# Vector engine edge loop: window start offsets are loaded into registers in batches ahead of the window adds

A Trainium2 kernel in raw Bass, reviewed for correctness before it was run.

## The reference

~~~python
import numpy as np
import jax
import jax.numpy as jnp
def _softmax(x, axis=-1):
    return jax.nn.softmax(x, axis=axis)
def _gelu(x):
    return jax.nn.gelu(x, approximate=True)
def _silu(x):
    return jax.nn.silu(x)
def _sigmoid(x):
    return jax.nn.sigmoid(x)
def _layernorm(x, axis=-1, eps=1e-05):
    m = jnp.mean(x, axis=axis, keepdims=True)
    v = jnp.var(x, axis=axis, keepdims=True)
    return (x - m) / jnp.sqrt(v + eps)
def _scatter_add(tgt, idx, src, axis=0):
    return tgt.at[idx].add(src)
def _segment_sum(src, seg, n):
    return jax.ops.segment_sum(src, seg, n)
kernel_name = 'mk_gnn_resnorm_d2_gnn_r16_2f83c0'
def setup_inputs(seed: int=0):
    np.random.seed(seed)
    _w = jnp.asarray
    def _rec_inputs():
        import jax
        import jax.numpy as jnp
        _gk = jax.random.key(seed)
        x = -8.776e-05 + 1 * jax.random.normal(jax.random.fold_in(_gk, 1), (2500, 128), jnp.float32)
        _s = jax.random.randint(jax.random.fold_in(_gk, 2), (40000,), 0, 2500, jnp.int32)
        _d = jax.random.randint(jax.random.fold_in(_gk, 3), (40000,), 0, 2500, jnp.int32)
        _loop = jnp.arange(2500, dtype=jnp.int32)
        src = jnp.concatenate([_s, _d, _loop])
        dst = jnp.concatenate([_d, _s, _loop])
        _o = jnp.argsort(dst, stable=True)
        src = src[_o]
        dst = dst[_o]
        edge_attr_100 = 0.000154925 + 1.00009 * jax.random.normal(jax.random.fold_in(_gk, 12), (82500, 100), jnp.float32)
        edge_weight = jax.random.uniform(jax.random.fold_in(_gk, 14), (82500,), jnp.float32, 0.0, 0.999998)
        return (x, src, dst, edge_attr_100, edge_weight)
    x, src, dst, edge_attr_100, edge_weight = _rec_inputs()
    def _L0_gnn_setup():
        import jax, jax.numpy as jnp
        import numpy as np
        N = 2500
        E = 25000
        H = 128
        F = 128
        G = 100
        L = 6
        CUTOFF = 10.0
        PI = float(np.pi)
        LOG2 = float(np.log(2.0))
        def ssp(x):
            return jax.nn.softplus(x) - LOG2
        key = jax.random.key(seed)
        ks = jax.random.split(key, 14)
        s = 0.05
        return {'z': jax.random.normal(ks[0], (N, H), dtype=jnp.float32), 'edge_index': jax.random.randint(ks[1], (2, E), 0, N), 'edge_length': jax.random.uniform(ks[2], (E,), dtype=jnp.float32), 'edge_attr': jax.random.normal(ks[3], (E, G), dtype=jnp.float32), 'mlp_w1': jax.random.normal(ks[4], (L, G, F), dtype=jnp.float32) * s, 'mlp_b1': jnp.zeros((L, F), dtype=jnp.float32), 'mlp_w2': jax.random.normal(ks[5], (L, F, F), dtype=jnp.float32) * s, 'mlp_b2': jnp.zeros((L, F), dtype=jnp.float32), 'conv_w1': jax.random.normal(ks[6], (L, H, F), dtype=jnp.float32) * s, 'conv_w2': jax.random.normal(ks[7], (L, F, H), dtype=jnp.float32) * s, 'conv_b2': jnp.zeros((L, H), dtype=jnp.float32), 'lin_w': jax.random.normal(ks[8], (L, H, H), dtype=jnp.float32) * s, 'lin_b': jnp.zeros((L, H), dtype=jnp.float32)}
    _L0_gnn_all = _L0_gnn_setup()
    _L0_gnn_in = {k: v for k, v in _L0_gnn_all.items() if k in ('mlp_w1', 'mlp_b1', 'mlp_w2', 'mlp_b2', 'conv_w1', 'conv_w2', 'conv_b2', 'lin_w', 'lin_b')}
    del _L0_gnn_all
    def _L1_gnn_setup():
        import jax, jax.numpy as jnp
        import numpy as np
        N_NODES = 3125
        N_EDGES = 50000
        D = 128
        L = 3
        key = jax.random.key(seed)
        ks = jax.random.split(key, 8)
        h = jax.random.normal(ks[0], (N_NODES, D), dtype=jnp.float32)
        src = jax.random.randint(ks[1], (N_EDGES,), 0, N_NODES, dtype=jnp.int32)
        dst = jax.random.randint(ks[2], (N_EDGES,), 0, N_NODES, dtype=jnp.int32)
        w_scale = 0.05
        W1 = jax.random.normal(ks[3], (L, D, D), dtype=jnp.float32) * w_scale
        b1 = jnp.zeros((L, D), dtype=jnp.float32)
        W2 = jax.random.normal(ks[4], (L, D, D), dtype=jnp.float32) * w_scale
        b2 = jnp.zeros((L, D), dtype=jnp.float32)
        eps = jnp.zeros((L,), dtype=jnp.float32)
        return {'h': h, 'src': src, 'dst': dst, 'W1': W1, 'b1': b1, 'W2': W2, 'b2': b2, 'eps': eps}
    _L1_gnn_all = _L1_gnn_setup()
    _L1_gnn_in = {k: v for k, v in _L1_gnn_all.items() if k in ('W1', 'b1', 'W2', 'b2', 'eps')}
    del _L1_gnn_all
    return {'x': x, 'src': src, 'dst': dst, 'edge_attr_100': edge_attr_100, 'edge_weight': edge_weight, 'L0_gnn_mlp_w1': _L0_gnn_in['mlp_w1'], 'L0_gnn_mlp_b1': _L0_gnn_in['mlp_b1'], 'L0_gnn_mlp_w2': _L0_gnn_in['mlp_w2'], 'L0_gnn_mlp_b2': _L0_gnn_in['mlp_b2'], 'L0_gnn_conv_w1': _L0_gnn_in['conv_w1'], 'L0_gnn_conv_w2': _L0_gnn_in['conv_w2'], 'L0_gnn_conv_b2': _L0_gnn_in['conv_b2'], 'L0_gnn_lin_w': _L0_gnn_in['lin_w'], 'L0_gnn_lin_b': _L0_gnn_in['lin_b'], 'L1_gnn_W1': _L1_gnn_in['W1'], 'L1_gnn_b1': _L1_gnn_in['b1'], 'L1_gnn_W2': _L1_gnn_in['W2'], 'L1_gnn_b2': _L1_gnn_in['b2'], 'L1_gnn_eps': _L1_gnn_in['eps']}
def reference(x, src, dst, edge_attr_100, edge_weight, L0_gnn_mlp_w1, L0_gnn_mlp_b1, L0_gnn_mlp_w2, L0_gnn_mlp_b2, L0_gnn_conv_w1, L0_gnn_conv_w2, L0_gnn_conv_b2, L0_gnn_lin_w, L0_gnn_lin_b, L1_gnn_W1, L1_gnn_b1, L1_gnn_W2, L1_gnn_b2, L1_gnn_eps):
    import jax
    import jax.numpy as jnp
    def _L0_gnn_ref(z, edge_index, edge_length, edge_attr, mlp_w1, mlp_b1, mlp_w2, mlp_b2, conv_w1, conv_w2, conv_b2, lin_w, lin_b):
        import jax, jax.numpy as jnp
        import numpy as np
        N = 2500
        E = 25000
        H = 128
        F = 128
        G = 100
        L = 6
        CUTOFF = 10.0
        PI = float(np.pi)
        LOG2 = float(np.log(2.0))
        def ssp(x):
            return jax.nn.softplus(x) - LOG2
        src = edge_index[0]
        dst = edge_index[1]
        C = 0.5 * (jnp.cos(edge_length * PI / CUTOFF) + 1.0)
        C = C * (edge_length <= CUTOFF) * (edge_length >= 0.0)
        h = z
        for l in range(L):
            W = ssp(edge_attr @ mlp_w1[l] + mlp_b1[l]) @ mlp_w2[l] + mlp_b2[l]
            W = W * C[:, None]
            xf = h @ conv_w1[l]
            msg = xf[src] * W
            agg = jax.ops.segment_sum(msg, dst, num_segments=N)
            x2 = agg @ conv_w2[l] + conv_b2[l]
            h = h + (ssp(x2) @ lin_w[l] + lin_b[l])
        return h
    def _L1_gnn_ref(h, src, dst, W1, b1, W2, b2, eps):
        import jax, jax.numpy as jnp
        import numpy as np
        N_NODES = 3125
        N_EDGES = 50000
        D = 128
        L = 3
        n = h.shape[0]
        for l in range(W1.shape[0]):
            agg = jax.ops.segment_sum(h[src], dst, num_segments=n)
            z = (1.0 + eps[l]) * h + agg
            hid = jnp.maximum(z @ W1[l] + b1[l], 0.0)
            h = hid @ W2[l] + b2[l]
        return h
    edge_index = jnp.stack([src, dst])
    x = _layernorm(x + _L0_gnn_ref(x, edge_index, edge_weight, edge_attr_100, L0_gnn_mlp_w1, L0_gnn_mlp_b1, L0_gnn_mlp_w2, L0_gnn_mlp_b2, L0_gnn_conv_w1, L0_gnn_conv_w2, L0_gnn_conv_b2, L0_gnn_lin_w, L0_gnn_lin_b), axis=-1)
    x = _layernorm(x + _L1_gnn_ref(x, src, dst, L1_gnn_W1, L1_gnn_b1, L1_gnn_W2, L1_gnn_b2, L1_gnn_eps), axis=-1)
    return x
_drawn_inputs = setup_inputs
def setup_inputs(seed=0):
    import zlib
    import numpy as np
    out = dict(_drawn_inputs(seed))
    spreads = {'L0_gnn_mlp_b1': (0.0, 0.1),
     'L0_gnn_mlp_b2': (0.0, 0.1),
     'L0_gnn_conv_b2': (0.0, 0.1),
     'L0_gnn_lin_b': (0.0, 0.1),
     'L1_gnn_b1': (0.0, 0.1),
     'L1_gnn_b2': (0.0, 0.1),
     'L1_gnn_eps': (0.0, 0.1)}
    factors = {}
    for name, (base, spread) in spreads.items():
        noise = np.random.default_rng([zlib.crc32(name.encode()), seed]).standard_normal(out[name].shape)
        drawn = base * np.exp(spread * noise) if base else spread * noise
        out[name] = jnp.asarray(drawn.astype(out[name].dtype))
    for name, factor in factors.items():
        out[name] = (out[name] * factor).astype(out[name].dtype)
    return out
~~~

## The kernel before

This version passed the check below.

Parts that the change does not touch are left out, as marked.

~~~python
import concourse.bass as bass
from concourse import mybir
from contextlib import ExitStack
import math
P = 128
N = 2500
E = 82500
F = 128
G = 100
L0 = 6
L1 = 3
TPG = 4
GE = TPG * P
S = 6
U = 18
Q = U // S
NG = -(-E // GE)
NIT = NG // U
assert NG % U == 0 and U % S == 0
EP = NG * GE
LAST_TILES = -(-(E - (NG - 1) * GE) // P)
WIN = 32
KMAX = N // WIN + 1
CH = 512
NCH = -(-N // CH)
NP = NCH * CH
START_MAX = N
NCOL = N + WIN
NB = NP // P
HB = 2
BG = NG // (L0 * NIT)
BT = BG * TPG
ADD_LAG = 6
EARLY_AT = [((c + 1) * CH * NG // N + ADD_LAG) // U + 1 for c in range(NCH - 1)]
assert len(set(EARLY_AT)) == NCH - 1 and EARLY_AT[-1] < NIT
assert S % HB == 0 and U % HB == 0
assert BG * L0 * NIT == NG and BG == Q
COUNT_MAX = 255
LOW = P
CUTOFF = 10.0
LN2 = math.log(2.0)
XCLAMP = 40.0
LOG_MAX = 50.0
LN_EPS = 1e-5
EW_W1, EW_W2, EW_N = 0, F, 2 * F
ONES_ROW = 96
G1 = 112
NW_CW2, NW_LIN, NW_NEXT, NW_CB2, NW_LB, NW_N = 0, F, 2 * F, 3 * F, 3 * F + 1, 3 * F + 2
GW_W1, GW_W2, GW_B1, GW_B2, GW_EPS, GW_N = 0, F, 2 * F, 2 * F + 1, 2 * F + 2, 2 * F + 3
COUNT_STEP = [4, 4, 5, 6, 8, 9, 10, 11, 13, 13, 14, 15]
assert len(COUNT_STEP) == BT
def gnn_program(nc, xT_d, srcc_d, dst_d, plan_d, ew_d, attr_d, edge_w_d, b2_d, first_w_d, node_w_d, gin_w_d,
                ident_d, iota_d, out_d):
    f32, i32, bf16, i16 = mybir.dt.float32, mybir.dt.int32, mybir.dt.bfloat16, mybir.dt.int16
    ACT, ALU, AX = mybir.ActivationFunctionType, mybir.AluOpType, mybir.AxisListType
    RMAX = bass.bass_isa.ReduceOp.max
    table_d = [nc.dram_tensor(f"node_table{i}", [NP, F], f32, kind="Internal").ap() for i in range(2)]
    with ExitStack() as ctx:
        def sb(name, shape, dt=f32):
            return ctx.enter_context(nc.sbuf_tensor(name, shape, dt))
        def psum(name, n):
            return [ctx.enter_context(nc.psum_tensor(f"{name}{i}", [P, 512], f32)) for i in range(n)]
        def sem(name):
            return ctx.enter_context(nc.semaphore(name))
        def slot_sems(name, n=S):
            return [sem(f"{name}{i}") for i in range(n)]
        hT = sb("hT", [P, NP])
        aggT = sb("aggT", [P, NP])
# ... lines 69 to 88 left out
        base_f = sb("base_f", [P, NG])
        base_pad = sb("base_pad", [P, S + NG], i32)
        base_i = base_pad[:, S:S + NG]
        span_max = sb("span_max", [P, 1])
        span_i = sb("span_i", [P, 1], i32)
# ... lines 94 to 99 left out
        dst_i, src_part = dst_i.bitcast(i32), src_part.bitcast(i32)
        ends, ends_all, span = (scratch[:, (4 * TPG + 2 * i) * NG:(4 * TPG + min(2 * i + 2, 5)) * NG] for i in range(3))
        TABLES, ALL = (4 * TPG + 5) * NG, (NB + 1) * NCOL // 2
        CLEAR_ACT = TABLES + 2 * NP
        CLEAR_WAITING = CLEAR_ACT + 2400
        CLEAR_DVE = CLEAR_ACT + 7000
        CLEAR_POOL = CLEAR_DVE + 4800
# ... lines 107 to 109 left out
        SRC = 2 * NG * TPG
        src_low, src_pair = (half_parts[:, i * SRC:(i + 1) * SRC].bitcast(f32) for i in range(2))
        low_hot = half_parts[:, 2 * SRC:2 * SRC + 2 * LOW].rearrange("p (a n) -> p a n", a=2)
        pair_hot = half_parts[:, 2 * SRC + 2 * LOW:2 * (SRC + LOW + NB * WIN)].rearrange("p (a n) -> p a n", a=2)
        dst_hot = sb("dst_hot", [P, 2, TPG, WIN], bf16)
        ones_mat = sb("ones_mat", [P, P], bf16)
        rel_count = sb("rel_count", [P, BT])
# ... lines 117 to 127 left out
        cut_now = sb("cut_now", [P, U * TPG])
        win_now = sb("win_now", [P, WIN])
        xc = sb("xc", [P, 2, GE])
        first_w = xc[:, 1, 0:F]
# ... lines 132 to 135 left out
        lg = msg[:, 0:2, :]
        onehot = sb("onehot", [P, 3, HB * TPG, WIN])
        msg_flat = msg[:, :, :].rearrange("p b n -> p (b n)").bitcast(bf16)
        hi, mid, lo = parts = [hi_mid[:, 0, :], hi_mid[:, 1, :], msg_flat[:, 0:NP]]
        ps_h, ps_w, ps_a = (psum(name, 2) for name in ("ps_h", "ps_w", "ps_a"))
        ps_pair = ctx.enter_context(nc.psum_tensor("ps_pair", [P, 1024], f32))
        ps_t = [ps_pair[:, 0:512], ps_pair[:, 512:1024]]
        ps_c = ps_pair[:, 0:(NB + 1) * WIN]
        dst_in, first_in, plan_in, consts_in, consts_set = (sem(s) for s in
            ("dst_in", "first_in", "plan_in", "consts_in", "consts_set"))
# ... lines 146 to 181 left out
        def load_passes(eng):
            eng.wait_ge(ready, 1)
            return eng.value_load(passes[0:1, 0:1], min_val=1, max_val=KMAX)
        class Uses:
            def __init__(self, eng, n):
                self.eng, self.n, self.regs = eng, n, {}
            def ready(self, *uses):
                for u in uses:
                    self.value(u)
                return self
            def value(self, u, scale=1, prime=1):
                key = (u // S + prime, scale)
                if key not in self.regs:
                    self.regs[key] = self.eng.snap((self.n * Q + (key[0] + 1)) * scale)
                return self.regs[key]
            def wait(self, sems, u):
                self.eng.wait_ge(sems[u % S], self.value(u))
# ... lines 199 to 214 left out
        def half_steps(layer, step_a, sem_b, before=0):
            return ((0, slice(0, CH // 2), half_step, layer * HALF_COPIED + step_a),
                    (1, slice(CH // 2, CH), sem_b, layer * NCH + NCH + before))
        def tiles_at(i):
            return [q for q in range(BT) if COUNT_STEP[q] == i]
        def nodes_in(c):
            return min(CH, N - c * CH)
        def col(t, c):
            return t[:, c * CH:(c + 1) * CH]
        def load_early(eng, it, least=0):
            return eng.value_load(early_now[0:1, bass.ds(it, 1)], min_val=least, max_val=NCH - 1)
        def load_most_edges(eng):
            eng.wait_ge(counts_ready, 1)
            return eng.value_load(most_edges_i[0:1, 0:1], min_val=0, max_val=COUNT_MAX + 1)
        block = ctx.enter_context(nc.Block())
        @block.sync
        def _(sp):
# ... lines 232 to 238 left out
            def edge_weights(layer):
                sp.dma_start(edge_w[:, :], edge_w_d[bass.ds(layer, 1)].rearrange("a p t -> (a p) t")
                             ).then_inc(edge_w_in, 16)
                sp.dma_start(b2_row[:, :], b2_d[bass.ds(layer, 1)].rearrange("a p t -> (a p) t")
                             ).then_inc(edge_w_in, 16)
            sp.dma_start(node_w[:, :], node_w_d[0]).then_inc(node_w_in, 16)
            edge_weights(0)
            K = load_passes(sp)
            def edge_loads(layer):
                with sp.Fori(0, K) as k:
                    with sp.Fori(0, NIT) as it:
                        uses = Uses(sp, layer * (K * NIT) + k * NIT + it)
                        for u in range(U):
                            g = it * U + u
                            uses.wait(mm1_done, u - S)
                            sp.dma_start(attr[:, u % S, :], attr_d[bass.ds(g, 1)].rearrange("a p t -> (a p) t")
                                         ).then_inc(attr_in[u % S], 16)
            with sp.Fori(0, L0) as layer:
# ... lines 257 to 264 left out
            with sp.Fori(0, L1) as g:
                sp.wait_ge(gin_w_free, g + 1)
                sp.dma_start(gin_w[:, :], gin_w_d[bass.ds(g, 1)].rearrange("a p t -> (a p) t")
                             ).then_inc(gin_w_in, 16)
        @block.gpsimd
        def _(pool):
# ... lines 271 to 281 left out
            K = load_passes(pool)
            def gather(layer, tables, half):
# ... lines 284 to 286 left out
                with pool.Fori(0, K) as k:
                    for it in range(NIT):
                        uses = Uses(pool, layer * (K * NIT) + k * NIT + it)
                        for u in range(U):
# ... lines 291 to 293 left out
                            for t in range(TPG if g < NG - 1 else LAST_TILES):
                                pool.indirect_dma_start(
                                    out=rows[:, u % S, t * F:(t + 1) * F], out_offset=None, in_=table_d[half][:, :],
                                    in_offset=bass.IndirectOffsetOnAxis(ap=src_all[:, g * TPG + t:g * TPG + t + 1], axis=0),
                                ).then_inc(rows_in[u % S], 16)
            with pool.Fori(0, L0 // 2) as pair:
# ... lines 300 to 307 left out
        def _(pe):
# ... lines 309 to 321 left out
            K = load_passes(pe)
            def aggregate(uses, u, source):
                uses.wait(hot_done, u - u % HB)
                uses.wait(add_done, u - 2)
                for t in range(TPG):
                    mm = pe.matmul(ps_a[u % 2][:, 0:WIN], source[:, t * F:(t + 1) * F], onehot[:, u % U // HB % 3, u % HB * TPG + t, :],
                                   start=(t == 0), stop=(t == TPG - 1))
                mm.then_inc(agg_done[u % S], 1)
# ... lines 330 to 336 left out
            def aggregate_messages(uses, u):
# ... lines 338 to 340 left out
                for t in range(TPG):
                    mm = pe.matmul(ps_a[u % 2][:, 0:WIN], msg[:, u % 3, t * F:(t + 1) * F],
                                   onehot[:, u % U // HB % 3, u % HB * TPG + t, :], start=(t == 0), stop=(t == TPG - 1))
                mm.then_inc(agg_done[u % S], 1)
            def count_tile(uses, q):
                j, t = q // TPG, q % TPG
                uses.wait_count(tile_hot[t], j)
                if t == 0:
                    uses.wait_count(count_added, j - 1)
                for first in range(0, NB * WIN, 512):
                    end = min(first + 512, NB * WIN)
                    pe.matmul(ps_c[:, first:end], low_hot[:, q % 2, :], pair_hot[:, q % 2, first:end],
                              start=(t == 0), stop=(t == TPG - 1), skip_group_check=True)
                pe.matmul(ps_c[:, NB * WIN:(NB + 1) * WIN], ones_mat[:, :], dst_hot[:, j % 2, t, :],
# ... lines 355 to 483 left out
            def turn(g, c):
# ... lines 485 to 489 left out
                mm.then_inc(turned, 1)
            def sums(g, c, r, blocks):
                for b in blocks:
                    first, last = (r, b) == (0, 0), (r, b) == (2, NB - 1)
                    if c == 0 and b % (CH // P) == 0:
                        pe.wait_ge((hi_done, mid_done, lo_done)[r], g * NCH + b // (CH // P) + 1)
                    if first:
                        pe.wait_ge(agg_in, g * NCH + c + 1)
                    mm = pe.matmul(ps_t[c % 2][:, 0:nodes_in(c)], parts[r][:, b * P:(b + 1) * P],
                                   counts[:, b, c * CH:c * CH + nodes_in(c)], start=first, stop=last)
                    if last:
                        mm.then_inc(agg_sum, 1)
# ... lines 502 to 520 left out
            with pe.Else():
# ... lines 522 to 525 left out
                with pe.Fori(0, L1) as g:
                    early, late = range(0, NB - CH // P), range(NB - CH // P, NB)
                    sums(g, 0, 0, early)
                    pe.wait_ge(h_done, (g + L0) * NCH)
                    turn(g, NCH - 1)
                    sums(g, 0, 1, early)
                    sums(g, 0, 0, late)
                    sums(g, 0, 1, late)
                    sums(g, 0, 2, range(NB))
                    for c in range(1, NCH + 1):
                        if c < NCH:
                            sums(g, c, 0, range(NB))
                        if c == 1:
                            pe.wait_ge(gin_w_in, g * 16 + 16)
                        gin_prod1(g, c - 1)
                        if c < NCH:
                            sums(g, c, 1, range(NB))
                        gin_prod2(g, c - 1)
                        if c < NCH:
                            sums(g, c, 2, range(NB // 2))
                            pe.wait_ge(h_done, (g + L0) * NCH + c)
                            turn(g + 1, c - 1)
                            sums(g, c, 2, range(NB // 2, NB))
            layer_norm(1)
            for c in range(NCH):
# ... lines 551 to 558 left out
        def _(act):
# ... lines 560 to 563 left out
            def store(rows_of_chunk, c, copies, half):
                def to(table):
                    act.wait_ge(proj_copied, copies + 2)
                    act.dma_start(table_rows[table][bass.ds(c, 1)].rearrange("c p j f -> (c p) j f"),
                                  rows_of_chunk.rearrange("p (j f) -> p j f", f=F)).then_inc(table_in, 16)
                if isinstance(half, int):
# ... lines 570 to 589 left out
            K = load_passes(act)
# ... lines 591 to 604 left out
            with act.Fori(0, L0) as layer:
# ... lines 606 to 659 left out
                act.wait_ge(h_kept, layer * NCH + NCH + 1)
                act.dma_start(node_w[:, :], node_w_d[bass.ds(layer + 1, 1)].rearrange("a p t -> (a p) t")
                              ).then_inc(node_w_in, 16)
            act.wait_ge(table_in, (L0 + 1) * NCH * 16)
# ... lines 664 to 689 left out
            def keep_turned(g, c):
                act.wait_ge(turned, g * NCH + c + 1)
                if not isinstance(g, int):
                    act.wait_ge(lo_done, g * NCH + c + 1 - NCH)
                act.copy(stage[:, c, :], ps_a[c % 2][:, :]).then_inc(staged, 1)
            act.sem_inc(agg_in, 2)
            act.sem_inc(agg_sum, 1)
# ... lines 697 to 705 left out
            with act.Else():
                for c in range(NCH - 1):
                    keep_turned(0, c)
                with act.Fori(0, L1) as g:
                    for c in range(NCH + 1):
                        if c == NCH - 1:
                            act.wait_ge(turned, g * NCH + NCH)
                            act.copy(stage[:, c, :], ps_a[c % 2][:, :]).then_inc(staged, 1)
                        if c < NCH:
                            act.wait_ge(agg_sum, g * NCH + 1)
# ... lines 716 to 733 left out
            for c in range(NCH):
                act.wait_ge(out_prod, c + 1)
                act.copy(stage[:, c, :], ps_t[c % 2]).then_inc(out_copied, 1)
                act.wait_ge(out_copied, c + 1)
                full = min((N - c * CH) // P, CH // P)
                act.dma_start(out_d[c * CH:c * CH + full * P, :].rearrange("(j p) f -> p j f", p=P),
                              stage[:, c, 0:full * F].rearrange("p (j f) -> p j f", f=F)).then_inc(out_done, 16)
                rest = min(N - c * CH, CH) - full * P
                if rest:
                    act.dma_start(out_d[c * CH + full * P:N, :], stage[0:rest, c, full * F:(full + 1) * F]
# ... lines 744 to 746 left out
        def _(dve):
# ... lines 748 to 756 left out
            grouped = dst_f[:, :].rearrange("p (g t) -> p g t", t=TPG)
            dve.tensor_reduce(base_f[:, :], grouped, AX.X, ALU.min)
            dve.tensor_reduce(ends[:, 1, :], grouped, AX.X, ALU.max).then_inc(pre, 1)
            dve.wait_ge(pre, 2)
# ... lines 761 to 773 left out
            dve.wait_ge(pre, 7)
            dve.tensor_scalar(span_s[:, :], span_i[:, :], WIN.bit_length() - 1, None, ALU.arith_shift_right
                              ).then_inc(pre, 1)
            dve.wait_ge(pre, 8)
# ... lines 778 to 780 left out
            dve.wait_ge(consts_in, 16 * 3)
            dve.tensor_scalar(cut[:, :], len_raw, 0.0, CUTOFF, ALU.max, ALU.min).then_inc(pre, 1)
            dve.tensor_scalar(len_mask, len_raw, 0.0, None, ALU.is_ge).then_inc(pre, 1)
            dve.wait_ge(src_in, 16)
# ... lines 785 to 789 left out
                              ).then_inc(src_split, 1)
            dve.wait_ge(src_split, 3)
            dve.tensor_scalar(src_pair, src_part, float(WIN), 1.0, ALU.mult, ALU.add).then_inc(src_split, 1)
            dve.wait_ge(src_split, 4)
            dve.wait_ge(plan_in, 16)
            dve.tensor_tensor(plan[:, 0:NG], base_f[:, :], plan[:, 0:NG], ALU.subtract).then_inc(pre, 1)
            dve.tensor_scalar(sorted_dst[:, :], span_max[:, :], float(WIN), None, ALU.is_lt).then_inc(pre, 1)
            dve.wait_ge(pre, 13)
            dve.tensor_reduce(slack[:, :], plan[:, 0:NG], AX.X, ALU.min).then_inc(pre, 1)
            dve.wait_ge(pre, 14)
            dve.scalar_tensor_tensor(out=sorted_dst[:, :], in0=slack[:, :], scalar=0.0, in1=sorted_dst[:, :],
                                     op0=ALU.is_ge, op1=ALU.mult).then_inc(pre, 1)
            dve.wait_ge(pre, 15)
            dve.tensor_scalar(early_now[:, :], plan[:, NG:NG + NIT], sorted_dst[:, :], None, ALU.mult
                              ).then_inc(early_set, 1)
            dve.tensor_tensor(grouped, grouped, base_f[:, :].unsqueeze(2).broadcast_to([P, NG, TPG]),
                              ALU.subtract).then_inc(pre, 1)
            prepare_edge_weights(0)
            dve.memset(scratch[:, CLEAR_WAITING:CLEAR_DVE], 0.0).then_inc(dve_cleared, 1)
            dve.scalar_tensor_tensor(out=len_raw, in0=len_raw, scalar=CUTOFF, in1=len_mask,
                                     op0=ALU.is_le, op1=ALU.mult).then_inc(pre, 1)
            dve.wait_ge(cosine_done, 1)
            dve.tensor_scalar(cut[:, :], cut[:, :], 1.0, 0.5, ALU.add, ALU.mult).then_inc(pre, 1)
            dve.wait_ge(pre, 18)
            dve.tensor_tensor(cut[:, :], cut[:, :], len_raw, ALU.mult).then_inc(pre, 1)
            dve.wait_ge(pre, 19)
            dve.memset(scratch[:, 0:TABLES], 0.0).then_inc(dve_cleared, 1)
            dve.wait_ge(act_cleared, 2)
            dve.wait_ge(pool_cleared, 2)
            dve.wait_ge(dve_cleared, 3)
            K = load_passes(dve)
            def windows_of(t, first, tiles):
                return (win_now[:, :].unsqueeze(1).broadcast_to([P, tiles, WIN]),
                        t[:, first:first + tiles].unsqueeze(2).broadcast_to([P, tiles, WIN]))
            def match(u, signal):
                win, dst = windows_of(rel_now, u % U * TPG, HB * TPG)
                dve.tensor_tensor(onehot[:, u % U // HB % 3, :, :], win, dst, ALU.is_equal).then_inc(signal[u % S], 1)
            def weigh(uses, u):
                hot = onehot[:, u % U // HB % 3, :, :]
                uses.wait(equal_done, u)
                dve.tensor_tensor(hot, hot, windows_of(cut_now, u % U * TPG, HB * TPG)[1], ALU.mult
                                  ).then_inc(hot_done[u % S], 1)
            def add_window(uses, u, it, sums):
                start = dve.value_load(base_pad[0:1, bass.ds(it * U + (u + S), 1)], min_val=0, max_val=START_MAX)
                window = aggT[:, bass.ds(start, WIN)]
                uses.wait(agg_done, u)
                uses.wait(add_done, u - 1)
                dve.tensor_tensor(window, window, sums, ALU.add).then_inc(add_done[u % S], 1)
            def message(uses, turn, it, u):
                if u % HB == 0:
                    match(u, equal_done)
                uses.wait(mm2_done, u)
                wait_rows(dve, turn, it, u)
                dve.tensor_tensor(msg[:, u % 3, :], ps_w[u % 2][:, :], rows[:, u % S, :], ALU.mult
                                  ).then_inc(msg_done[u % S], 1)
                if u % HB == 0:
                    weigh(uses, u)
            def window_starts(k, turn):
                dve.tensor_copy(win_now[:, :], iota[:, bass.ds(k * WIN, WIN)]).then_inc(win_set, 1)
                dve.wait_ge(win_set, turn * 2 + 1)
                dve.tensor_scalar(base_i[:, :], base_f[:, :], win_now[:, 0:1], float(START_MAX), ALU.add, ALU.min
                                  ).then_inc(win_set, 1)
            def count_slices_now(b, n):
                rel_in, below, inside = (in_window[:, j, :] for j in range(3))
                dve.tensor_copy(rel_count[:, :], rel[:, bass.ds(b * BT, BT)]).then_inc(count_slices, 1)
                dve.tensor_copy(low_count[:, :], src_low[:, bass.ds(b * BT, BT)]).then_inc(count_slices, 1)
                dve.tensor_copy(pair_count[:, :], src_pair[:, bass.ds(b * BT, BT)]).then_inc(count_slices, 1)
                dve.wait_ge(count_slices, n * 8 + 3)
                dve.tensor_scalar(rel_in, rel_count[:, :], win_now[:, 0:1], None, ALU.subtract).then_inc(count_slices, 1)
                dve.wait_ge(count_slices, n * 8 + 4)
                dve.tensor_scalar(below, rel_in, float(WIN), None, ALU.is_lt).then_inc(count_slices, 1)
                dve.tensor_tensor(pair_count[:, :], pair_count[:, :], rel_in, ALU.add).then_inc(count_slices, 1)
                dve.wait_ge(count_slices, n * 8 + 6)
                dve.scalar_tensor_tensor(out=inside, in0=rel_in, scalar=0.0, in1=below, op0=ALU.is_ge, op1=ALU.mult
                                         ).then_inc(count_slices, 1)
                dve.wait_ge(count_slices, n * 8 + 7)
                dve.tensor_tensor(pair_count[:, :], pair_count[:, :], inside, ALU.mult).then_inc(count_slices, 1)
            def count_hot(uses, q, n):
                if q == 0:
                    dve.wait_ge(count_slices, n * 8 + 8)
                before = q - 2
                uses.wait_count(tile_counted[before % TPG], before // TPG)
                if q % TPG == 0:
                    win, dst = windows_of(rel_count, q, TPG)
                    dve.tensor_tensor(dst_hot[:, q // TPG % 2, :, :], win, dst, ALU.is_equal)
                dve.tensor_scalar(low_hot[:, q % 2, :], iota[:, 0:LOW], low_count[:, q:q + 1], None, ALU.is_equal)
                dve.tensor_scalar(pair_hot[:, q % 2, :], iota[:, 1:NB * WIN + 1], pair_count[:, q:q + 1], None,
                                  ALU.is_equal).then_inc(tile_hot[q % TPG], 1)
            def add_counts(uses, j, b):
                start = dve.value_load(base_i[0:1, bass.ds(b * BG + j, 1)], min_val=0, max_val=START_MAX)
                window = counts[:, :, bass.ds(start, WIN)]
                uses.wait_count(tile_counted[TPG - 1], j)
                uses.wait_count(count_added, j - 1)
                dve.tensor_tensor(window, window, ps_c.rearrange("p (b w) -> p b w", w=WIN), ALU.add
                                  ).then_inc(count_added, 1)
            def iteration_slices(it, n):
                dve.tensor_copy(rel_now[:, :], rel[:, bass.ds(it * (U * TPG), U * TPG)]).then_inc(slices_set, 1)
                dve.tensor_copy(cut_now[:, :], cut[:, bass.ds(it * (U * TPG), U * TPG)]).then_inc(slices_set, 1)
                dve.wait_ge(slices_set, n * 2 + 2)
            def chunk_clamp(done):
                dve.wait_ge(n_prod1, done)
                dve.tensor_scalar(step_one, ps_t[0], node_w[:, NW_CB2:NW_CB2 + 1], XCLAMP, ALU.add, ALU.min
                                  ).then_inc(n_clamp, 1)
            def chunk_ssp(done):
                dve.wait_ge(n_act, done)
                dve.scalar_tensor_tensor(out=step_one, in0=ps_t[0], scalar=cb2_ln2[:, :],
                                         in1=step_one, op0=ALU.add, op1=ALU.max).then_inc(n_ssp, 1)
            def chunk_h(start, done):
                dve.wait_ge(n_prod2, done)
                dve.wait_ge(h_kept, done)
                for out, signal in ((step_one, h_done), (hT[:, bass.ds(start, CH)], h_kept)):
                    dve.scalar_tensor_tensor(out=out, in0=ps_t[1], scalar=node_w[:, NW_LB:NW_LB + 1],
                                             in1=hT[:, bass.ds(start, CH)], op0=ALU.add, op1=ALU.add
                                             ).then_inc(signal, 1)
            def after_edges(layer):
                with dve.If(layer < L0 - 1):
                    prepare_edge_weights(layer + 1)
                with dve.Else():
                    dve.tensor_reduce(most_edges[:, :], counts[:, NB, 0:N], AX.X, ALU.max).then_inc(pre, 1)
                    dve.wait_ge(pre, 20)
                    dve.tensor_scalar(most_edges_i[:, :], most_edges[:, :], float(COUNT_MAX + 1), None, ALU.min
                                      ).then_inc(counts_ready, 1)
            with dve.Fori(0, L0) as layer:
                dve.wait_ge(node_w_in, layer * 16 + 16)
                dve.tensor_scalar(cb2_ln2[:, :], node_w[:, NW_CB2:NW_CB2 + 1], -LN2, None, ALU.add
                                  ).then_inc(cb2_set, 1)
                with dve.Fori(0, K) as k:
                    dve.wait_ge(cb2_set, layer + 1)
                    dve.wait_ge(agg_clear, layer + 1)
                    window_starts(k, layer * K + k)
                    with dve.Fori(0, NIT) as it:
                        n = dve.snap(layer * (K * NIT) + k * NIT + it)
                        uses = Uses(dve, n)
                        uses.ready(-1)
                        turn = layer * K + k
                        counted = dve.snap(layer * NIT + it)
                        for i in range(U):
                            if i >= 5:
                                add_window(uses, i - 5, it, ps_a[(i - 5) % 2][:, 0:WIN])
                            else:
                                with dve.If(it > 0):
                                    add_window(uses, i - 5, it, ps_a[(i - 5) % 2][:, 0:WIN])
                                    if i < 3:
                                        message(uses, turn, it, i - 3)
                            if i >= 3:
                                message(uses, turn, it, i - 3)
                            uses.wait(log_done, i)
                            dve.scalar_tensor_tensor(out=hid[:, i % 3, :], in0=xc[:, i % 2, :], scalar=LOG_MAX,
                                                     in1=ps_h[i % 2][:, :], op0=ALU.min, op1=ALU.max
                                                     ).then_inc(ssp_done[i % S], 1)
                            if i == 0:
                                with dve.If(load_early(dve, it) > 0):
                                    chunk_clamp(layer * NCH + load_early(dve, it, 1))
                            if i == 1:
                                with dve.If(load_early(dve, it) > 0):
                                    chunk_ssp(layer * NCH + load_early(dve, it, 1))
                            if i == 2:
                                with dve.If(load_early(dve, it) > 0):
                                    early = load_early(dve, it, 1)
                                    chunk_h(dve.snap(early * CH - CH), layer * NCH + early)
                                dve.wait_ge(win_set, (layer * K + k) * 2 + 2)
                                uses.wait(hot_done, -2)
                                iteration_slices(it, n)
                                count_slices_now(counted, n)
                            for q in tiles_at(i):
                                count_hot(uses, q, n)
                            for q in tiles_at(i - 2):
                                if q % TPG == TPG - 1:
                                    add_counts(uses, q // TPG, counted)
                    uses = Uses(dve, layer * (K * NIT) + k * NIT + (NIT - 1))
                    for i in range(U, U + 5):
                        add_window(uses, i - 5, NIT - 1, ps_a[(i - 5) % 2][:, 0:WIN])
                        if i - 3 < U:
                            message(uses, layer * K + k, NIT - 1, i - 3)
                with dve.If(load_early(dve, NIT - 1) > 0):
                    for (i, half, prod1, value), signal in zip(half_steps(layer, HALF_PROD1, n_prod1), (half_step, n_clamp)):
                        dve.wait_ge(prod1, value)
                        dve.tensor_scalar(step_one[:, half], ps_h[i][:, 0:CH // 2], node_w[:, NW_CB2:NW_CB2 + 1],
                                          XCLAMP, ALU.add, ALU.min).then_inc(signal, 1)
                    for (i, half, act, value), signal in zip(half_steps(layer, HALF_ACT, n_act), (half_step, n_ssp)):
                        dve.wait_ge(act, value)
                        dve.scalar_tensor_tensor(out=step_one[:, half], in0=ps_h[i][:, 0:CH // 2], scalar=cb2_ln2[:, :],
                                                 in1=step_one[:, half], op0=ALU.add, op1=ALU.max).then_inc(signal, 1)
                    for out, signals in ((step_one, (half_step, h_done)), (col(hT, NCH - 1), (None, h_kept))):
                        for (i, half, prod2, value), signal in zip(half_steps(layer, HALF_PROD2, n_prod2), signals):
                            if out is step_one:
                                dve.wait_ge(prod2, value)
                                dve.wait_ge(h_kept, layer * NCH + NCH)
                            op = dve.scalar_tensor_tensor(out=out[:, half], in0=ps_w[i][:, 0:CH // 2],
                                                          scalar=node_w[:, NW_LB:NW_LB + 1],
                                                          in1=col(hT, NCH - 1)[:, half], op0=ALU.add, op1=ALU.add)
                            if signal is not None:
                                op.then_inc(signal, 1)
                with dve.Else():
                    for c in range(NCH + 2):
                        if c < NCH:
                            dve.wait_ge(n_prod1, layer * NCH + c + 1)
                            dve.tensor_scalar(xc[:, c % 2, :], ps_h[c % 2][:, :], node_w[:, NW_CB2:NW_CB2 + 1],
                                              XCLAMP, ALU.add, ALU.min).then_inc(n_clamp, 1)
                        if 1 <= c <= NCH:
                            d = c - 1
                            dve.wait_ge(n_act, layer * NCH + d + 1)
                            dve.scalar_tensor_tensor(out=hid[:, d % 2, :], in0=ps_h[d % 2][:, :], scalar=cb2_ln2[:, :],
                                                     in1=lg[:, d % 2, :], op0=ALU.add, op1=ALU.max).then_inc(n_ssp, 1)
                        if c >= 2:
                            d = c - 2
                            dve.wait_ge(n_prod2, layer * NCH + d + 1)
                            dve.scalar_tensor_tensor(out=col(hT, d), in0=ps_w[d % 2][:, :],
                                                     scalar=node_w[:, NW_LB:NW_LB + 1], in1=col(hT, d),
                                                     op0=ALU.add, op1=ALU.add).then_inc(h_done, 1)
                    dve.sem_inc(h_kept, NCH)
                after_edges(layer)
                with dve.If(layer < L0 - 1):
                    dve.memset(aggT[:, :], 0.0).then_inc(agg_clear, 1)
# ... lines 1004 to 1046 left out
            with dve.If(most > COUNT_MAX):
                with dve.Fori(0, L1) as g:
                    set_eps1(g)
                    dve.memset(aggT[:, :], 0.0).then_inc(agg_clear, 1)
                    with dve.Fori(0, K) as k:
# ... lines 1052 to 1054 left out
                        with dve.Fori(0, NIT) as it:
# ... lines 1056 to 1059 left out
                            for i in range(U + 1):
                                if i < U and i % HB == 0:
                                    match(i, hot_done)
                                if i >= 1:
                                    add_window(uses, i - 1, it, ps_a[(i - 1) % 2][:, 0:WIN])
                                    dve.sem_inc(msg_done[(i - 1) % S], 1)
                    for c in range(NCH + 2):
# ... lines 1067 to 1091 left out
def kernel(x, src, dst, edge_attr_100, edge_weight, L0_gnn_mlp_w1, L0_gnn_mlp_b1, L0_gnn_mlp_w2, L0_gnn_mlp_b2,
# ... lines 1093 to 1097 left out
    def arr(a):
        return np.asarray(a)
    def padded(a, n, value=0):
        return np.concatenate([a, np.full((n - a.shape[0],) + a.shape[1:], value, a.dtype)])
    def by_column(a):
        return np.ascontiguousarray(a.reshape(NG * TPG, P).T)
    xT = np.ascontiguousarray(padded(arr(x), NP).T)
    src_c = by_column(padded(arr(src), EP))
# ... lines 1106 to 1135 left out
    for name, a in (("xT", xT), ("src", src_c), ("dst", dst_c), ("plan", plan), ("edge_len", ew_c), ("attr", attr),
# ... lines 1137 to 1139 left out
        args.append(nc.dram_tensor(f"in_{name}", a.shape, mybir.dt.from_np(a.dtype), kind="ExternalInput").ap())
    out = nc.dram_tensor("out", (N, F), mybir.dt.float32, kind="ExternalOutput").ap()
    gnn_program(nc, *args, out)
    return run_bass_kernel_spmd(nc, [arrays], core_ids=[0]).results[0]["out"]
~~~

## The change

Each window add on the Vector engine used to load its own start offset from `base_pad` into a register just before building the `aggT` window. The change loads offsets in batches of five, four, four and five per 18-group trip, at the steps in `STARTS_AT`, and once more for the five adds that drain the pipeline after the loop. `add_window` then takes a ready register value. This removes the load latency from the front of most adds while keeping only a few registers live.

~~~diff
--- before.py
+++ after.py
@@ -9,8 +9,9 @@
 G = 100
 L0 = 6
 L1 = 3
 TPG = 4
+STARTS_AT = (0, 5, 9, 13)
 GE = TPG * P
 S = 6
 U = 18
 Q = U // S
@@ -828,10 +829,13 @@
                 hot = onehot[:, u % U // HB % 3, :, :]
                 uses.wait(equal_done, u)
                 dve.tensor_tensor(hot, hot, windows_of(cut_now, u % U * TPG, HB * TPG)[1], ALU.mult
                                   ).then_inc(hot_done[u % S], 1)
-            def add_window(uses, u, it, sums):
-                start = dve.value_load(base_pad[0:1, bass.ds(it * U + (u + S), 1)], min_val=0, max_val=START_MAX)
+            def load_starts(u, it, groups):
+                return nc.values_load_multi_w_load_instructions(
+                    base_pad[0:1, bass.ds(it * U + (u + S), groups)], engines=(mybir.EngineType.DVE,),
+                    min_val=0, max_val=START_MAX)[1]
+            def add_window(uses, u, start, sums):
                 window = aggT[:, bass.ds(start, WIN)]
                 uses.wait(agg_done, u)
                 uses.wait(add_done, u - 1)
                 dve.tensor_tensor(window, window, sums, ALU.add).then_inc(add_done[u % S], 1)
@@ -923,13 +927,16 @@
                         uses.ready(-1)
                         turn = layer * K + k
                         counted = dve.snap(layer * NIT + it)
                         for i in range(U):
+                            if i in STARTS_AT:
+                                starts = load_starts(i - 5, it, min([at for at in STARTS_AT if at > i] + [U]) - i)
+                                first = i
                             if i >= 5:
-                                add_window(uses, i - 5, it, ps_a[(i - 5) % 2][:, 0:WIN])
+                                add_window(uses, i - 5, starts[i - first], ps_a[(i - 5) % 2][:, 0:WIN])
                             else:
                                 with dve.If(it > 0):
-                                    add_window(uses, i - 5, it, ps_a[(i - 5) % 2][:, 0:WIN])
+                                    add_window(uses, i - 5, starts[i - first], ps_a[(i - 5) % 2][:, 0:WIN])
                                     if i < 3:
                                         message(uses, turn, it, i - 3)
                             if i >= 3:
                                 message(uses, turn, it, i - 3)
@@ -956,10 +963,11 @@
                             for q in tiles_at(i - 2):
                                 if q % TPG == TPG - 1:
                                     add_counts(uses, q // TPG, counted)
                     uses = Uses(dve, layer * (K * NIT) + k * NIT + (NIT - 1))
+                    starts = load_starts(U - 5, NIT - 1, 5)
                     for i in range(U, U + 5):
-                        add_window(uses, i - 5, NIT - 1, ps_a[(i - 5) % 2][:, 0:WIN])
+                        add_window(uses, i - 5, starts[i - U], ps_a[(i - 5) % 2][:, 0:WIN])
                         if i - 3 < U:
                             message(uses, layer * K + k, NIT - 1, i - 3)
                 with dve.If(load_early(dve, NIT - 1) > 0):
                     for (i, half, prod1, value), signal in zip(half_steps(layer, HALF_PROD1, n_prod1), (half_step, n_clamp)):
~~~

## The check

The check is the build for the chip, then a run in the instruction-level simulator with its race detector on. The run must end, and the outputs must be finite and agree with the reference within bounds. The ways it can end:

A. it passes
B. a data race: two accesses to the same memory (SBUF, PSUM or DRAM) that nothing orders, a PSUM bank conflict among them
C. a semaphore race: a wait that different increments can meet, or an increment or clear that is not ordered with a wait and can change what the wait sees
D. deadlock or hang: instructions wait on each other for ever, whether the build finds the cycle, the simulator stops, or the run times out
E. NaN or inf turns up in an output or on the way
F. wrong values: finite, but they differ from the reference by more than the check allows
G. a read of memory that was never written or still holds another tile's data, or an access out of bounds
H. the build refuses the kernel: no space, an operand or instruction that the hardware rules do not allow, or a check of the builder such as low-precision accumulation
I. the chip stops the program with an error

## The review, before the run

**Index arithmetic.** NG is 162, U is 18, NIT is 9 and S is 6. The batch sizes from `min([at for at in STARTS_AT if at > i] + [U]) - i` are 5, 4, 4 and 5. A batch taken at `first` starts at column `it*U + first - 5 + S`. So `starts[i - first]` is column `it*U + (i - 5) + S`, which the old single load read. In the loop the last column is 8*18 + 14 + 4 = 162. The tail `load_starts(U - 5, NIT - 1, 5)` reads 163 to 167, and `base_pad` has 168 columns. Safe.

**Offsets against their writer.** `window_starts` writes `base_i`, columns 6 to 167, on the same engine. In the edge loop the explicit wait on that write is `dve.wait_ge(win_set, (layer * K + k) * 2 + 2)` at `i == 2` of each trip. The Trainium skill's VectorE page says program order alone does not make a same-engine read-after-write safe, so this wait matters.
- At `it == 0`, the batch at `i == 0` runs before that wait. It reads columns 1 to 5, outside the written range, so there is no overlap.
- The batches at 5, 9 and 13 follow the wait.
- For `it > 0`, the wait was met in the first trip.
- `base_i` is not rewritten within a pass, so loading up to four steps early returns the same values.

**First trip of each pass: least trust.** The batch at `i == 0` sits outside `with dve.If(it > 0)`. At `it == 0` it loads pad columns 1 to 5. The old code loaded them only inside the If, so the pad was needed only to keep the static bound non-negative. No shown line writes `base_pad[:, 0:S]`; `window_starts` writes only `base_i`. The load probably sees fill bytes.

The five values are used only inside `If(it > 0)`, and `starts` is replaced at `i == 5`. They therefore reach no address and no sum. They are also int32 register contents, so no NaN arithmetic sees them. The danger is a simulator that rejects the uninitialised load itself, or a runtime check of `min_val=0, max_val=START_MAX` that fires on the garbage. Nothing shown settles either point.

**Remaining caller.** The branch under `dve.If(most > COUNT_MAX)` still calls `add_window(uses, i - 1, it, ...)`, whose third argument is now the start. It builds, because `bass.ds(it, WIN)` stays inside `aggT`, but the branch would add every window at column `it`. It runs only if a node has more than 255 incoming edges. Here there are 82,500 edges over 2,500 nodes, a mean degree of 33 from random draws, so it is not entered. This is a real regression in an untested path.

**Semaphores.** No increment or wait was added or removed. `add_window` keeps `uses.wait(agg_done, u)`, `uses.wait(add_done, u - 1)` and its increment. The loads wait on nothing, so moving them cannot close a cycle. PSUM use of `ps_a[(i - 5) % 2]` is unchanged.

**Overlapping windows.** Consecutive windows in `aggT` can overlap. The wait on the previous `add_done` still orders each read-modify-write. Safe.

**Registers and scope.** At most five start registers are live at once, since each batch is last used before the next is loaded. Each batch is loaded outside the If blocks that use it, so the definition dominates every use. `first` and `starts` shadow nothing needed in the Vector function. The batched loader receives one engine and a dynamic one-row slice. Its acceptance of that slice, and `[1]` being the value list, cannot be confirmed from the shown code.

**Numerics.** The sums and their order are identical to the passing version.

The one open suspicion is the unused load of the unwritten pad. An integer load whose result is discarded most likely goes unnoticed.

Chances: A 0.53, B 0.03, C 0.01, D 0.02, E 0.01, F 0.03, G 0.27, H 0.05, I 0.05.

Forecast: A

## The result

The version read memory that it had not written, or went out of bounds.

~~~text
RuntimeError: Attempt to read data for sbuf tensor base_pad (id: 28) accessed memory that's uninitialized
~~~

## The repair

A later version passed the same check. Against the failing version:

~~~diff
--- before.py
+++ after.py
@@ -809,21 +809,22 @@
             dve.memset(scratch[:, CLEAR_WAITING:CLEAR_DVE], 0.0).then_inc(dve_cleared, 1)
             dve.scalar_tensor_tensor(out=len_raw, in0=len_raw, scalar=CUTOFF, in1=len_mask,
                                      op0=ALU.is_le, op1=ALU.mult).then_inc(pre, 1)
             dve.wait_ge(cosine_done, 1)
             dve.tensor_scalar(cut[:, :], cut[:, :], 1.0, 0.5, ALU.add, ALU.mult).then_inc(pre, 1)
             dve.wait_ge(pre, 18)
             dve.tensor_tensor(cut[:, :], cut[:, :], len_raw, ALU.mult).then_inc(pre, 1)
             dve.wait_ge(pre, 19)
             dve.memset(scratch[:, 0:TABLES], 0.0).then_inc(dve_cleared, 1)
+            dve.memset(base_pad[:, 0:S], 0).then_inc(dve_cleared, 1)
             dve.wait_ge(act_cleared, 2)
             dve.wait_ge(pool_cleared, 2)
-            dve.wait_ge(dve_cleared, 3)
+            dve.wait_ge(dve_cleared, 4)
             K = load_passes(dve)
             def windows_of(t, first, tiles):
                 return (win_now[:, :].unsqueeze(1).broadcast_to([P, tiles, WIN]),
                         t[:, first:first + tiles].unsqueeze(2).broadcast_to([P, tiles, WIN]))
             def match(u, signal):
                 win, dst = windows_of(rel_now, u % U * TPG, HB * TPG)
                 dve.tensor_tensor(onehot[:, u % U // HB % 3, :, :], win, dst, ALU.is_equal).then_inc(signal[u % S], 1)
             def weigh(uses, u):
                 hot = onehot[:, u % U // HB % 3, :, :]
~~~

## Why

**The cause.** The start offsets live in `base_pad`, but only part of it has a writer in the code shown. `base_i = base_pad[:, S:S + NG]`, with S = 6 and NG = 162, covers columns 6 to 167, and of this tensor `window_starts` writes only `base_i`. Columns 0 to 5 are padding.

Before the change, `add_window` did its own `dve.value_load`. For steps 0 to 4 that call stood inside `with dve.If(it > 0)`. The lowest column read there was at `it = 1`, `i = 0`: 18 - 5 + 6 = 19. On trip `it = 0` the first add was at `i = 5`, which read column 0 + 0 + 6 = 6. No trip read the padding.

The change put the load in front of the branch:

`if i in STARTS_AT:`
`starts = load_starts(i - 5, it, min([at for at in STARTS_AT if at > i] + [U]) - i)`

The first line is a Python test made while the kernel is built, so it does not guard a trip at run time. With `i = 0` and `it = 0` the slice starts at 0*18 + (-5) + 6 = 1 and takes min(5, 9, 13, 18) - 0 = 5 elements, columns 1 to 5. Their values are used only under `If(it > 0)`, so on this trip they are discarded. The load still executes, and the simulator stopped at "Attempt to read data for sbuf tensor base_pad (id: 28) accessed memory that's uninitialized".

**Other reads of the tensor.** The batches at 5, 9 and 13 start at column 6 or later and follow the `win_set` wait of step 2. The tail load reads 163 to 167. `add_counts` reads through `base_i`. The message gives no columns, but the arithmetic leaves only 1 to 5.

**The repair.** `dve.memset(base_pad[:, 0:S], 0).then_inc(dve_cleared, 1)` writes columns 0 to 5. Raising the wait from `dve.wait_ge(dve_cleared, 3)` to 4 makes the Vector engine wait for that write before `load_passes` and the layer loop. Both lines belong together, and no other line of the repair changes.

It is a cure for this read: the bytes are now written, the read is ordered after the write, and zero lies within `min_val=0, max_val=START_MAX`. The results do not depend on it, since the five values remain unused on that trip. Performing the first batch only where `it > 0` would remove the read itself; not run.

**Not touched.** The branch under `dve.If(most > COUNT_MAX)` still passes `it` where `add_window` now expects a start. The repair leaves it so, and the later version passed. That the branch would then add at wrong columns follows from the code; not run.

**Not settled.** The evidence does not show whether `min_val` and `max_val` produce a check at run time.

## On a chip

By the code, the five values loaded on trip 0 reach no address and no sum, so the load would most likely be harmless on a chip and only the checker objects. Nothing shown says whether the chip would act on `min_val=0, max_val=START_MAX` for leftover bytes that fall outside that range.

## The review in hindsight

The review found the cause: it named the batch at `i == 0`, counted columns 1 to 5, noted that no shown line writes `base_pad[:, 0:S]`, and gave G 0.27. It still chose A. The step that went wrong is "An integer load whose result is discarded most likely goes unnoticed."

That argued from the consumers: no address, no sum, no NaN arithmetic. A check for unwritten memory judges the read itself, so the fate of the value is no defence. "Nothing shown settles either point" left the suspicion open, yet the forecast leaned on the load going unnoticed.

The code held the evidence. `base_i` begins at S, its writer covers nothing below it, and the passing version read columns below 6 on no trip because its load for steps 0 to 4 sat inside `If(it > 0)`. So the earlier pass gave no support for the new read.

## What to carry to other kernels

When a load is hoisted out of a conditional, work out its address on the trips that the condition used to skip, and name the instruction that wrote those bytes. The simulator here, which tracks unwritten memory, rejected the read although the loaded value was never used. Padding that only keeps an index non-negative needs a write, with a wait or an explicit drain that orders it before the read, once any executed register load reads it.
